# A change to a kernel

A Trainium2 kernel in raw Bass. Each change is traced through the code before it is run; then its result is given, and at the end why.

## The inputs

The reference program's inputs, by name, type and shape:

~~~text
x: float32 [3125, 256]
src: int32 [53125]
dst: int32 [53125]
edge_attr_10: float32 [53125, 10]
edge_attr_4: float32 [53125, 4]
edge_weight: float32 [53125]
L0_gnn_w_00_0: float32 [64, 64]
L0_gnn_w_11_0: float32 [64, 64]
L0_gnn_w_01_1: float32 [64, 64]
L0_gnn_w_10_1: float32 [64, 64]
L0_gnn_fc_w1: float32 [10, 64]
L0_gnn_fc_w2: float32 [64, 1]
L1_gnn_W1: float32 [512, 512]
L1_gnn_b1: float32 [512]
L1_gnn_W2: float32 [512, 256]
L1_gnn_b2: float32 [256]
L2_gnn_W: float32 [256, 256]
L2_gnn_att_src: float32 [8, 32]
L2_gnn_att_dst: float32 [8, 32]
L2_gnn_bias: float32 [256]
L2_gnn_ln_gamma: float32 [256]
L2_gnn_ln_beta: float32 [256]
L3_gnn_epsilon: float32 [1, 1]
L3_gnn_w1: float32 [512, 256]
L3_gnn_b1: float32 [512]
L3_gnn_g1: float32 [512]
L3_gnn_beta1: float32 [512]
L3_gnn_w2: float32 [256, 512]
L3_gnn_b2: float32 [256]
L3_gnn_g2: float32 [256]
L3_gnn_beta2: float32 [256]
~~~

## The kernel

This version passes the check below. Parts that the changes do not touch are left out, as marked.

~~~python
from contextlib import ExitStack
import numpy as np
import concourse.bass as bass
import concourse.mybir as mybir
F32 = mybir.dt.float32
I32 = mybir.dt.int32
ALU = mybir.AluOpType
ACT = mybir.ActivationFunctionType
AX = mybir.AxisListType
DVE_ONLY = (mybir.EngineType.DVE,)
PE_ONLY = (mybir.EngineType.PE,)
SP_ONLY = (mybir.EngineType.SP,)
P = 128
# ... lines 14 to 17 left out
U = 8
NT = 440
assert NT % U == 0 and NT * P >= E + NW * (P - 1)
ER = 125
EC = E // ER
MUL = 64
HID = 512
HEADS, CH = 8, 32
RB, RS = 10, 12
EG = -(-EC // RS)
EB = 4
assert ER * EC == E and EG % EB == 0
REC = 7
SRC, DST, EWT, COEF = 0, 1, 2, 3
A0 = 5 * P
ACCW = A0 + 4
FAR = 1.0e6
BIG = 1.0e30
EPS = 1e-5
SLOPE = 0.2
C_RAD = float(np.float32(1.679177) / 8.0 / np.sqrt(2.0 * MUL) / 4.0)
def wait_at_least(eng, sem, value):
    if not isinstance(value, int) or value > 0:
        eng.wait_ge(sem, value)
def wait_alone(eng, sem, value, waited):
    if not isinstance(value, int) or value > 0:
        eng.wait_ge(sem, value)
        eng.sem_inc(waited, 1)
def over_tiles(eng, step):
    for u in range(U):
        step(u, u, 0)
    with eng.Fori(1, NT // U) as it:
        for u in range(U):
            step(it * U + u, u, it)
def over_bodies(eng, count, step):
    step(0)
    with eng.Fori(1, count) as it:
        step(it)
def over_windows(eng, step):
    step(0, 0, 0)
    step(1, 1, 0)
    with eng.Fori(1, NW // 2) as i:
# ... lines 60 to 65 stand in the diff
    def link(self, ins):
        ins.then_inc(self.sem, 1)
        self.at = self.at + 1
        self.eng.wait_ge(self.sem, self.at)
def one(ap):
    return ap.rearrange("p a f -> p (a f)")
def gnn_kernel(nc, x, src, dst, attr10, attr4, ew, w00, w11, w01, w10, fc1, fc2, W1, b1, W2, b2,
               gW, att_s, att_d, gbias, ggam, gbet, eps3, w1, b31, g1, be1, w2, b32, g2, be2, out):
    with ExitStack() as ctx:
        def sb(name, shape, dt=F32):
            return ctx.enter_context(nc.sbuf_tensor(name, shape, dt))
        def sem(name):
            return ctx.enter_context(nc.semaphore(name))
        rec_d = nc.dram_tensor("rec_d", (E + P, REC), F32, kind="Internal").ap()
        tab0 = nc.dram_tensor("tab0", (N, D), F32, kind="Internal").ap()
        tab1 = nc.dram_tensor("tab1", (N, HID), F32, kind="Internal").ap()
        tab2 = nc.dram_tensor("tab2", (N, D + HEADS), F32, kind="Internal").ap()
        tab2a = nc.dram_tensor("tab2a", (N, HEADS), F32, kind="Internal").ap()
        tab3 = nc.dram_tensor("tab3", (N, D), F32, kind="Internal").ap()
        xs = sb("xs", [P, NW, D])
        accf = sb("acc", [P, NW * HID + 8 * HID])
        acc0 = accf[:, 0:NW * ACCW].rearrange("p (w f) -> p w f", f=ACCW)
        acc = accf[:, 0:NW * HID].rearrange("p (w f) -> p w f", f=HID)
        wbig = accf[:, NW * HID:]
        big = sb("big", [P, NW * HID])
        ring = sb("ring", [P, U, HID])
        rec = sb("rec", [P, NT, REC])
        w128 = sb("w128", [P, NT])
        plan = sb("plan", [P, NT + 2 * U], I32)
        first = plan[0:1, 0:NT]
        win = plan[32:33, :]
# ... lines 97 to 102 stand in the diff
        turned = sb("turned", [P, 2, A0])
        ident = sb("ident", [P, P])
        iota_n = sb("iota_n", [P, P])
        iota_i = sb("iota_i", [P, P], I32)
        ones = sb("ones", [P, P])
        st = sb("st", [P, NW, 6])
        mean = sb("mean", [P, NW])
        var = sb("var", [P, NW])
        rstd = sb("rstd", [P, NW])
        nbias = sb("nbias", [P, NW])
        tmpw = sb("tmpw", [P, NW])
        epsc = sb("epsc", [P, 1])
        wts = sb("wts", [P, 5 * D + 16])
        rows = ring[:, 2:5, :].rearrange("p u f -> p (u f)")
        ps = ctx.enter_context(nc.psum_tensor("ps", [P, 8, 512], F32))
        def by_window(table):
            return table[0:(NW - 1) * P, :].rearrange("(w p) f -> p w f", p=P)
        def store_rows(eng, table, w, rows_ap, s):
            if isinstance(w, int) and w == NW - 1:
                eng.dma_start(table[w * P:N, :], rows_ap[0:LAST, :]).then_inc(s, 16)
            else:
                eng.dma_start(table[bass.ds(w * P, P), :], rows_ap).then_inc(s, 16)
        a10 = big[0:ER, 0:EG * RS * RB]
        o = EG * RS * RB
        a4 = big[0:ER, o:o + EC * 4]; o += EC * 4
        ewn = big[0:ER, o:o + EC]; o += EC
        srci = big[0:ER, o:o + EC].bitcast(I32); o += EC
        dsti = big[0:ER, o:o + EC].bitcast(I32); o += EC
        recn = big[0:ER, o:o + EC * REC].rearrange("p (j c) -> p j c", c=REC); o += EC * REC
        assert o <= NW * HID
        o = 0
        dstf = accf[0:ER, o:o + EC]; o += EC
        junk = accf[0:ER, o:o + EC]; o += EC
        rad = accf[0:ER, o:o + EG * RS]; o += EG * RS
        blk = accf[0:ER, o:o + EB * RS * RB]; o += EB * RS * RB
        blkT = accf[0:RS * RB, o:o + EB * P]; o += EB * P
        hid = accf[:, o:o + EB * RS // 2 * P]; o += EB * RS // 2 * P
        cnt = accf[0:ER, o:o + NW + 1]; o += NW + 1
        S = accf[:, o:o + NW + 1]; o += NW + 1
        cw = accf[:, o:o + NW]; o += NW
        cwi = accf[:, o:o + NW].bitcast(I32); o += NW
        Tc = accf[:, o:o + NW]; o += NW
        zz = accf[:, o:o + NW]; o += NW
# ... lines 146 to 166 left out
        with nc.Block() as block:
# ... lines 168 to 192 left out
            def _(dve):
# ... lines 194 to 210 left out
                dve.tensor_copy(iota_n[:, :], iota_i[:, :])
                dve.tensor_copy(tile_f, tile_i).then_inc(s_dve, 1)
                dve.wait_ge(s_dve, 2)
                dve.tensor_scalar(i128, tile_f, 128.0, None, ALU.mult)
# ... lines 215 to 223 left out
        with nc.Block() as block:
            @block.vector
            def _(dve):
# ... lines 227 to 242 left out
                ch.link(dve.tensor_scalar(Dl, Tc, -128.0, None, ALU.mult))
# ... lines 244 to 246 left out
                ch.link(dve.tensor_tensor(dgo, Tc, ident[:, 0:NW], ALU.mult))
                ch.link(dve.tensor_reduce(Tcol, dgo, AX.X, ALU.add))
                ch.link(dve.tensor_tensor(dgo, cw, ident[:, 0:NW], ALU.mult))
                ch.link(dve.tensor_reduce(dcol, dgo, AX.X, ALU.add))
                ch.link(dve.tensor_scalar(dlb, ones[:, :], dcol, None, ALU.mult))
# ... lines 252 to 257 left out
                dve.tensor_scalar(win[0:1, U:U + NT], w128[32:33, :], 1.0 / P, None, ALU.mult).then_inc(s_plan, 1)
                def body(it):
# ... lines 260 to 265 left out
                    dve.tensor_scalar(rad[:, bass.ds(it * (EB * RS), EB * RS)], ps[0:ER, 7, 0:EB * RS],
                                      C_RAD, None, ALU.mult).then_inc(s_radk, 1)
                over_bodies(dve, nB, body)
                dve.wait_ge(s_radk, nB)
                dve.tensor_tensor(recn[:, :, COEF:COEF + 4], a4.rearrange("p (j c) -> p j c", c=4),
                                  rad[:, 0:EC].rearrange("p (j o) -> p j o", o=1).to_broadcast([ER, EC, 4]),
                                  ALU.mult).then_inc(s_recr, 1)
# ... lines 273 to 305 left out
            def _(act):
                def body(it):
                    for q in range(6):
                        act.wait_ge(s_h, it * 6 + q + 1)
                        v = ps[:, 1 + q, :].rearrange("p (b e) -> p b e", e=P)[:, :, 0:ER]
                        act.activation(hid[:, 512 * q:512 * (q + 1)].rearrange("p (b e) -> p b e", e=P)[:, :, 0:ER],
                                       v, ACT.Silu, scale=float(1.0 / np.sqrt(10.0))).then_inc(s_silu, 1)
# ... lines 313 to 321 left out
        def combine(dve, k, width):
# ... lines 323 to 327 left out
            ch.link(dve.tensor_scalar(mean[:, :], mean[:, :], 0.5, None, ALU.mult))
            ch.link(dve.tensor_scalar(tmpw[:, :], tmpw[:, :], 0.5, None, ALU.mult))
            ch.link(dve.tensor_tensor(tmpw[:, :], tmpw[:, :], tmpw[:, :], ALU.mult))
            ch.link(dve.tensor_tensor(var[:, :], qe, qo, ALU.add))
            ch.link(dve.tensor_scalar(var[:, :], var[:, :], 1.0 / width, None, ALU.mult))
# ... lines 333 to 335 left out
            ch.link(dve.tensor_tensor(nbias[:, :], mean[:, :], rstd[:, :], ALU.mult))
            dve.tensor_scalar(nbias[:, :], nbias[:, :], -1.0, None, ALU.mult).then_inc(s_ready, 1)
        def norm_stats(dve, k, view):
            with dve.Fori(0, NW) as w:
                dve.bn_stats(one(st[:, bass.ds(w, 1), :]), one(view[:, bass.ds(w, 1), :])).then_inc(s_bn, 1)
# ... lines 341 to 345 left out
        hn = big[:, 0:NW * D].rearrange("p (w f) -> p w f", f=D)
# ... lines 347 to 349 left out
        with nc.Block() as block:
            @block.vector
            def _(dve):
                norm_stats(dve, nm, xs)
                def put(t, half, m, k, scale):
                    o_ = wB[MUL * half:MUL * (half + 1), t, :]
                    o_ = o_[:, 0:MUL] if m is None else o_[:, MUL:].rearrange("p (o m) -> p o m", m=3)[:, :, m]
                    return dve.tensor_scalar(o_, w0raw[MUL * half:MUL * (half + 1), 0, MUL * k:MUL * (k + 1)],
                                             scale, None, ALU.mult)
# ... lines 359 to 362 left out
                for m in range(3):
                    put(2 + m, 0, m, 2, 1.0)
                    last = put(2 + m, 1, None, 1, float(np.float32(1.0 / np.sqrt(3.0))))
                last.then_inc(s_wl, 1)
                dve.wait_ge(s_wl, 1)
            @block.scalar
            def _(act):
                norm_root(act, nm)
                def step(w, u, i):
                    i = one(xs[:, bass.ds(w, 1), :])
                    o_ = one(hn[:, bass.ds(w, 1), :])
                    sc, bi = rstd[:, bass.ds(w, 1)], nbias[:, bass.ds(w, 1)]
                    act.activation(o_[:, 0:MUL], i[:, 0:MUL], ACT.Relu, bias=bi, scale=sc)
                    act.activation(o_[:, MUL:].rearrange("p (m o) -> p o m", m=3),
                                   i[:, MUL:].rearrange("p (o m) -> p o m", m=3),
                                   ACT.Relu, bias=bi, scale=sc).then_inc(s_h0, 1)
                over_windows(act, step)
            @block.gpsimd
            def _(pool):
                pool.memset(accf[:, 0:NW * ACCW], 0.0).then_inc(s_z0, 1)
                pool.wait_ge(s_z0, 1)
            @block.sync
            def _(sp):
                sp.wait_ge(s_h0, NW)
                sp.dma_start(by_window(tab0), hn[:, 0:NW - 1, :]).then_inc(s_t0, 16)
                sp.dma_start(tab0[(NW - 1) * P:N, :], hn[0:LAST, NW - 1, :]).then_inc(s_t0, 16)
                sp.wait_ge(s_t0, 32)
        s_g = [sem(f"gathered_{u}") for u in range(U)]
        s_idx = sem("sources")
        s_dl = sem("local_destinations")
        def gather_rows(pool, table, width, s_free, pas, s_rec=None):
            g0 = 16 * (NT // U) * pas
            def step(n, u, it):
                if u == 0 and s_rec is not None:
                    pool.wait_ge(s_rec, (it + 1) * (16 * U))
                if u % 4 == 0:
                    for k in range(4):
                        wait_at_least(pool, s_g[u + k], g0 + it * 16)
                    pool.tensor_copy(idx[:, u:u + 4], rec[:, bass.ds(n, 4), SRC]).then_inc(s_idx, 1)
                    wait_alone(pool, s_idx, pas * 2 * (NT // U) + it * 2 + u // 4 + 1, waited)
                wait_alone(pool, s_free, n + 1 - U, waited)
                pool.indirect_dma_start(ring[:, u, 0:width], None, table,
                                        bass.IndirectOffsetOnAxis(idx[:, u:u + 1], 0)).then_inc(s_g[u], 16)
            over_tiles(pool, step)
            for u in range(U):
                pool.wait_ge(s_g[u], g0 + 16 * (NT // U))
        def window_values(eng_only, n, lag):
            _, v = nc.values_load_multi_w_load_instructions(
                win[0:1, bass.ds(n + (U - lag), U)], engines=eng_only, min_val=0, max_val=NW - 1,
                skip_runtime_bounds_check_because="the plan clamps the window")
            return v
        def local_dst(dve, n, it, pas, s_oh, made):
            wait_at_least(dve, s_oh, made)
            dve.tensor_tensor(dl[:, :], rec[:, bass.ds(n, U), DST], w128[:, bass.ds(n, U)], ALU.subtract).then_inc(s_dl, 1)
# ... lines 417 to 426 stand in the diff
                with sp.Fori(0, NT // U) as it:
                    _, v = nc.values_load_multi_w_load_instructions(
                        first[0:1, bass.ds(it * U, U)], engines=SP_ONLY, min_val=0, max_val=E,
                        skip_runtime_bounds_check_because="the plan clamps the first edge")
                    for u in range(U):
                        sp.dma_start(rec[:, bass.ds(it * U + u, 1), :].rearrange("p a f -> p (a f)"),
                                     rec_d[bass.ds(v[u], P), :]).then_inc(s_rec, 16)
                    wait_alone(sp, s_rec, (it + 1) * (16 * U), waited)
            @block.gpsimd
            def _(pool):
                gather_rows(pool, tab0, D, s_acc, pas, s_rec)
            @block.scalar
            def _(act):
                def step(n, u, it):
                    if u == 0:
                        act.wait_ge(s_rec, (it + 1) * (16 * U))
                        wait_at_least(act, s_ohk, n)
# ... lines 444 to 452 stand in the diff
            def _(dve):
                state = {}
# ... lines 455 to 482 stand in the diff
                    mm(ps[:, b, 0:D], k[:, 0, :], h, start=True, stop=True)
                    for m in range(1, 4):
                        o_ = ps[:, b, D + P * (m - 1):D + P * m] if m < 3 else ps[:, b + 1, 0:P]
                        mm(o_, k[:, m, :], h4[:, 0:m + 1:m, :], start=True, stop=True)
                    mm(ps[:, b + 1, P:P + 1], oh[:, u, :], ones[:, 0:1], start=True, stop=True).then_inc(s_mm, 1)
                over_tiles(pe, step)
        deg = sb("deg", [P, NW])
        s_cp, s_tp, s_tk, s_mm, s_x, s_deg = sems("p0", "sums_kept", "turned", "turned_kept", "products", "added", "degree")
        with nc.Block() as block:
            @block.scalar
            def _(act):
                def step(w, u, i):
                    wait_at_least(act, s_tp, w - 1)
                    act.activation(stage[:, u, 0:A0], one(acc0[:, bass.ds(w, 1), 0:A0]), ACT.Copy).then_inc(s_cp, 1)
                over_windows(act, step)
            @block.tensor
            def _(pe):
                def step(w, u, i):
                    pe.wait_ge(s_cp, w + 1)
                    wait_at_least(pe, s_tk, w - 1)
                    for t in range(5):
                        last = nc.tensor.transpose(ps[:, 2 * u + t // 4, P * (t % 4):P * (t % 4 + 1)],
                                                   stage[:, u, P * t:P * (t + 1)], ident[:, :])
                    last.then_inc(s_tp, 1)
                    pe.wait_ge(s_tk, w + 1)
                    wait_at_least(pe, s_x, w - 1)
                    for t in range(5):
                        last = nc.tensor.matmul(ps[:, 4 + u, 0:D], turned[:, u, P * t:P * (t + 1)], wB[:, t, :],
                                                start=(t == 0), stop=(t == 4))
                    last.then_inc(s_mm, 1)
                over_windows(pe, step)
            @block.vector
            def _(dve):
                dve.tensor_copy(deg[:, :], acc0[:, :, A0]).then_inc(s_deg, 1)
                def step(w, u, i):
                    dve.wait_ge(s_tp, w + 1)
                    wait_at_least(dve, s_mm, w - 1)
                    dve.tensor_copy(turned[:, u, :], ps[:, 2 * u:2 * u + 2, :].rearrange("p b f -> p (b f)")[:, 0:A0]).then_inc(s_tk, 1)
                    dve.wait_ge(s_mm, w + 1)
                    xw = one(xs[:, bass.ds(w, 1), :])
                    dve.tensor_tensor(xw, xw, ps[:, 4 + u, 0:D], ALU.add).then_inc(s_x, 1)
# ... lines 524 to 530 left out
        V = big[:, :].rearrange("p (w f) -> p w f", f=HID)
        rdeg = sb("rdeg", [P, NW])
# ... lines 533 to 538 left out
        s_w, s_wd, s_h, s_t, s_tk, s_mm, s_uk, s_vk, s_st, s_z = sems(
            "n1", "weights", "difference", "rows", "turned", "turned_kept", "products", "u_kept",
            "v_kept", "stored", "cleared")
        s_st = [s_st, sem("n1_stored_1")]
        with nc.Block() as block:
# ... lines 544 to 556 left out
            def _(dve):
# ... lines 558 to 562 left out
                dve.reciprocal(rdeg[:, :], rdeg[:, :]).then_inc(s_wd, 1)
                def step(w, u, i):
                    dve.wait_ge(s_t, w + 1)
                    wait_at_least(dve, s_mm, w - 1)
                    dve.tensor_copy(turned[:, u, 0:D], ps[:, u, 0:D]).then_inc(s_tk, 1)
                    dve.wait_ge(s_mm, w + 1)
                    dve.tensor_tensor(one(V[:, bass.ds(w, 1), :]), ps[:, 4 + u, :], b1r, ALU.add).then_inc(s_vk, 1)
                over_windows(dve, step)
                dve.wait_ge(s_wd, 3)
            @block.scalar
            def _(act):
                norm_root(act, nm)
                def keep(w, u, i):
                    act.wait_ge(s_mm, w + 1)
                    wait_at_least(act, s_st[u], i * 16)
                    act.activation(ring[:, u, :], ps[:, 2 + u, :], ACT.Copy).then_inc(s_uk, 1)
                def step(w, u, i):
                    wait_at_least(act, s_t, w - 1)
                    act.activation(stage[:, u, 0:D], one(xs[:, bass.ds(w, 1), :]), ACT.Relu,
                                   bias=nbias[:, bass.ds(w, 1)], scale=rstd[:, bass.ds(w, 1)]).then_inc(s_h, 1)
                    if not isinstance(w, int) or w >= 1:
                        keep(w - 1, 1 - u, i - 1 + u)
                over_windows(act, step)
                keep(NW - 1, 0, NW // 2)
            @block.gpsimd
            def _(pool):
                accumulate_clear(pool, s_z, HID)
            @block.tensor
            def _(pe):
                pe.wait_ge(s_wd, 1)
                def step(w, u, i):
                    pe.wait_ge(s_h, w + 1)
                    wait_at_least(pe, s_tk, w - 1)
                    for k in range(2):
                        last = nc.tensor.transpose(ps[:, u, P * k:P * (k + 1)], stage[:, u, P * k:P * (k + 1)], ident[:, :])
                    last.then_inc(s_t, 1)
                    pe.wait_ge(s_tk, w + 1)
                    wait_at_least(pe, s_uk, w - 1)
                    wait_at_least(pe, s_vk, w - 1)
                    for b, weights in ((2, W1r[:, 2:4, :]), (4, Wd)):
                        for k in range(2):
                            last = nc.tensor.matmul(ps[:, b + u, :], turned[:, u, P * k:P * (k + 1)], weights[:, k, :],
# ... lines 605 to 612 stand in the diff
        pas = 1
        g0 = 16 * (NT // U) * pas
        with nc.Block() as block:
            @block.gpsimd
            def _(pool):
                gather_rows(pool, tab1, HID, s_za, pas)
            @block.scalar
            def _(act):
                def relu(m, u):
                    act.wait_ge(s_za, m + 1)
                    z = turned[:, u % 2, 0:HID]
                    act.activation(z, z, ACT.Relu).then_inc(s_z, 1)
                def step(n, u, it):
                    act.wait_ge(s_t, n + 1)
                    wait_at_least(act, s_x, n - 1)
                    act.activation(ohk[:, u % 2, 0, :], ps[:, u % 2, 0:P], ACT.Copy).then_inc(s_tk, 1)
                    if lagged(n, 1):
                        relu(n - 1, (u - 1) % U)
                over_tiles(act, step)
                relu(NT - 1, U - 1)
            @block.vector
            def _(dve):
                state = {}
                def hidden(m, u, it):
                    dve.wait_ge(s_x, m + 1)
                    dve.wait_ge(s_g[u], g0 + 16 + it * 16)
                    wait_at_least(dve, s_q, m - 1)
                    dve.tensor_tensor(turned[:, u % 2, 0:HID], ps[:, 2 + u % 2, :], ring[:, u, :], ALU.add).then_inc(s_za, 1)
                def add(m, u):
                    dve.wait_ge(s_q, m + 1)
                    wait_at_least(dve, s_acc, m)
                    a = one(acc[:, bass.ds(state["w"][(u + 3) % U], 1), 0:HID])
                    dve.tensor_tensor(a, a, ps[:, 4 + u % 2, :], ALU.add).then_inc(s_acc, 1)
                def step(n, u, it):
                    if u == 0:
                        local_dst(dve, n, it, pas, s_oh, n)
                        state["w"] = window_values(DVE_ONLY, n, 3)
                    wait_at_least(dve, s_q, n + 1 - U)
                    dve.tensor_scalar(oh[:, u, :], iota_n[:, :], dl[:, u:u + 1], None, ALU.is_equal).then_inc(s_oh, 1)
                    if lagged(n, 1):
                        hidden(n - 1, (u - 1) % U, it if u else it - 1)
                    if lagged(n, 3):
# ... lines 655 to 657 left out
                state["w"] = window_values(DVE_ONLY, NT, 3)
# ... lines 659 to 661 left out
            def _(pe):
                state = {}
                def products(m, u):
                    pe.wait_ge(s_z, m + 1)
                    wait_at_least(pe, s_acc, m - 1)
                    nc.tensor.matmul(ps[:, 4 + u % 2, :], oh[:, u, :], turned[:, u % 2, 0:HID],
                                     start=True, stop=True).then_inc(s_q, 1)
                def step(n, u, it):
                    if u == 0:
                        state["w"] = window_values(PE_ONLY, n, 0)
                    pe.wait_ge(s_oh, n + 1)
                    wait_at_least(pe, s_tk, n - 1)
                    nc.tensor.transpose(ps[:, u % 2, 0:P], oh[:, u, :], ident[:, :]).then_inc(s_t, 1)
                    if lagged(n, 2):
                        products(n - 2, (u - 2) % U)
                    pe.wait_ge(s_tk, n + 1)
                    wait_at_least(pe, s_za, n - 1)
                    nc.tensor.matmul(ps[:, 2 + u % 2, :], ohk[:, u % 2, 0, :], one(V[:, bass.ds(state["w"][u], 1), :]),
                                     start=True, stop=True).then_inc(s_x, 1)
                over_tiles(pe, step)
                products(NT - 2, U - 2)
                products(NT - 1, U - 1)
        s_cp, s_tp, s_tk, s_mm, s_t1, s_x = sems("p1", "sums_kept", "turned", "turned_kept", "products", "biased", "added")
        s_w = sem("p1_rows")
        with nc.Block() as block:
# ... lines 687 to 691 left out
            def _(act):
                def step(w, u, i):
                    wait_at_least(act, s_tp, w - 1)
                    act.activation(stage[:, u, 0:HID], one(acc[:, bass.ds(w, 1), 0:HID]), ACT.Copy).then_inc(s_cp, 1)
                over_windows(act, step)
            @block.tensor
            def _(pe):
                def step(w, u, i):
                    pe.wait_ge(s_cp, w + 1)
                    wait_at_least(pe, s_tk, w - 1)
                    for t in range(4):
                        last = nc.tensor.transpose(ps[:, u, P * t:P * (t + 1)], stage[:, u, P * t:P * (t + 1)], ident[:, :])
                    last.then_inc(s_tp, 1)
                    pe.wait_ge(s_tk, w + 1)
                    wait_at_least(pe, s_t1, w - 1)
                    for t in range(4):
                        last = nc.tensor.matmul(ps[:, 4 + u, 0:D], turned[:, u, P * t:P * (t + 1)], W2r[:, t, :],
                                                start=(t == 0), stop=(t == 3))
                    last.then_inc(s_mm, 1)
                over_windows(pe, step)
            @block.vector
            def _(dve):
                dve.wait_ge(s_w, 16)
                def step(w, u, i):
                    dve.wait_ge(s_tp, w + 1)
                    wait_at_least(dve, s_mm, w - 1)
                    dve.tensor_copy(turned[:, u, 0:HID], ps[:, u, :]).then_inc(s_tk, 1)
                    dve.wait_ge(s_mm, w + 1)
                    dve.scalar_tensor_tensor(ring[:, 0, 0:D], b2r, deg[:, bass.ds(w, 1)], ps[:, 4 + u, 0:D],
                                             ALU.mult, ALU.add).then_inc(s_t1, 1)
                    dve.wait_ge(s_t1, w + 1)
                    xw = one(xs[:, bass.ds(w, 1), :])
                    dve.scalar_tensor_tensor(xw, ring[:, 0, 0:D], rdeg[:, bass.ds(w, 1)], xw,
                                             ALU.mult, ALU.add).then_inc(s_x, 1)
                over_windows(dve, step)
                dve.wait_ge(s_x, NW)
        GA = D + 2 * HEADS
        gWa = wts[:, 0:2 * GA].rearrange("p (k f) -> p k f", k=2)
        attr_ = rows[:, 0:2 * D].rearrange("p (s f) -> p s f", s=2)
        h2 = big[:, 0:NW * GA].rearrange("p (w f) -> p w f", f=GA)
        MA = sb("MA", [P, NW, 2 * HEADS])
        Mx = sb("Mx", [P, NW, HEADS])
        sm = sb("sm", [P, NW, HEADS])
        nm = 2
        s_w, s_wa, s_ch, s_h, s_t, s_tk, s_mm, s_vk, s_st, s_z = sems(
            "n2", "weights", "scores_weights", "chain", "rows", "turned", "turned_kept", "products",
            "rows_kept", "stored", "cleared")
        with nc.Block() as block:
            @block.sync
            def _(sp):
# ... lines 742 to 744 left out
                def step(w, u, i):
                    sp.wait_ge(s_vk, w + 1)
                    store_rows(sp, tab2, w, one(h2[:, bass.ds(w, 1), 0:D + HEADS]), s_st)
                    store_rows(sp, tab2a, w, one(h2[:, bass.ds(w, 1), D:D + HEADS]), s_st)
# ... lines 749 to 751 left out
            def _(dve):
# ... lines 753 to 755 left out
                for k in range(2):
                    for s in range(2):
                        ch.link(dve.tensor_tensor(turned[:, 0, 0:D], gWa[:, k, 0:D], attr_[:, s, :], ALU.mult))
# ... lines 759 to 761 left out
                def step(w, u, i):
                    dve.wait_ge(s_t, w + 1)
                    wait_at_least(dve, s_mm, w - 1)
                    dve.tensor_copy(turned[:, u, 0:D], ps[:, u, 0:D]).then_inc(s_tk, 1)
                    dve.wait_ge(s_mm, w + 1)
                    dve.tensor_copy(one(h2[:, bass.ds(w, 1), :]), ps[:, 2 + u, 0:GA]).then_inc(s_vk, 1)
# ... lines 768 to 770 left out
            def _(act):
                norm_root(act, nm)
                def step(w, u, i):
                    wait_at_least(act, s_t, w - 1)
                    act.activation(stage[:, u, 0:D], one(xs[:, bass.ds(w, 1), :]), ACT.Relu,
                                   bias=nbias[:, bass.ds(w, 1)], scale=rstd[:, bass.ds(w, 1)]).then_inc(s_h, 1)
# ... lines 777 to 781 left out
            def _(pe):
                pe.wait_ge(s_wa, 1)
                def step(w, u, i):
                    pe.wait_ge(s_h, w + 1)
                    wait_at_least(pe, s_tk, w - 1)
                    for k in range(2):
                        last = nc.tensor.transpose(ps[:, u, P * k:P * (k + 1)], stage[:, u, P * k:P * (k + 1)], ident[:, :])
                    last.then_inc(s_t, 1)
                    pe.wait_ge(s_tk, w + 1)
                    wait_at_least(pe, s_vk, w - 1)
                    for k in range(2):
                        last = nc.tensor.matmul(ps[:, 2 + u, 0:GA], turned[:, u, P * k:P * (k + 1)], gWa[:, k, :],
                                                start=(k == 0), stop=(k == 1))
                    last.then_inc(s_mm, 1)
# ... lines 796 to 804 left out
        fl = ohk[:, 0, 0, :]
        mt = ohk[:, 0, 1, 0:TH]
        s_oh, s_as, s_dx, s_t, s_tk, s_set, s_ch, s_fl, s_ft, s_fk, s_mm, s_m1, s_m2, s_mx = sems(
            "m2", "onehots", "scores", "dst", "turned", "turned_kept", "set", "chain", "last",
            "turned_back", "back_kept", "products", "absent", "maximum", "merged")
# ... lines 810 to 813 left out
        with nc.Block() as block:
# ... lines 815 to 818 left out
            def _(act):
                def body(it):
# ... lines 821 to 823 left out
                    act.activation(as8.rearrange("p (u h) -> p u h", u=U), ring[:, :, 0:HEADS], ACT.Copy).then_inc(s_as2, U)
# ... lines 825 to 828 left out
                    act.activation(stage[0:TH, 1, 0:2 * P], ps[0:TH, 0, 0:2 * P], ACT.Copy).then_inc(s_tk, 1)
                    act.wait_ge(s_ft, it + 1)
                    act.activation(fl.rearrange("p (u s h) -> p s u h", s=2, h=HEADS),
                                   ps[:, 1, 0:2 * TH].rearrange("p (s u h) -> p s u h", s=2, h=HEADS),
                                   ACT.Copy).then_inc(s_fk, 1)
                over_bodies(act, nI, body)
            @block.vector
            def _(dve):
# ... lines 837 to 839 left out
                def body(it):
                    local_dst(dve, it * U, it, pas, s_oh, it)
                    wait_at_least(dve, s_t, it)
                    dve.tensor_copy(dlx.rearrange("p (u h) -> p u h", u=U),
                                    dl[:, :].rearrange("p (u o) -> p u o", o=1).to_broadcast([P, U, HEADS])).then_inc(s_dx, 1)
                    wait_at_least(dve, s_mm, it)
                    for u in range(U):
                        last = dve.tensor_scalar(oh[:, u, :], iota_n[:, :], dl[:, u:u + 1], None, ALU.is_equal)
                    last.then_inc(s_oh, 1)
# ... lines 849 to 852 left out
                    ch.link(dve.tensor_scalar(rst[:, 1:P], lst[:, 0:P - 1], -BIG, None, ALU.mult))
                    ch.link(dve.tensor_tensor_scan(run, rst, aT, -BIG, ALU.add, ALU.max))
                    dve.tensor_tensor(run, run, lst, ALU.mult).then_inc(s_fl, 1)
                    v = window_values(DVE_ONLY, it * U, 0)
                    dve.wait_ge(s_mm, it + 1)
                    p4 = ps[:, 2, 0:2 * TH].rearrange("p (u s h) -> p u s h", s=2, h=HEADS)
                    m3 = mt.rearrange("p (u h) -> p u h", u=U)
                    dve.tensor_scalar(m3, p4[:, :, 1, :], BIG, -BIG, ALU.mult, ALU.add).then_inc(s_m1, 1)
# ... lines 861 to 863 left out
                    for u in range(U):
                        m = one(Mx[:, bass.ds(v[u], 1), :])
# ... lines 866 to 871 left out
                ch.link(dve.scalar_tensor_tensor(MA[:, :, 0:HEADS], sm[:, :, :], SLOPE, sm[:, :, :], ALU.mult, ALU.max))
                ch.link(dve.tensor_copy(MA[:, :, HEADS:], h2[:, :, D + HEADS:GA]))
            @block.tensor
            def _(pe):
                def body(it):
# ... lines 877 to 886 left out
                    pe.wait_ge(s_oh, it + 1)
                    wait_at_least(pe, s_m2, it)
                    for u in range(U):
                        last = nc.tensor.matmul(ps[:, 2, 16 * u:16 * u + 16], oh[:, u, :], fl[:, 16 * u:16 * u + 16],
                                                start=True, stop=True)
                    last.then_inc(s_mm, 1)
                over_bodies(pe, nI, body)
        GQ = D + HEADS
        msg = sb("msg", [P, 2, GQ])
        ee = sb("ee", [P, 4, HEADS])
        s_oh, s_t, s_tk, s_x, s_ch, s_e, s_p, s_m, s_q, s_acc = sems(
            "e2", "onehot", "turned", "turned_kept", "expanded", "chain", "exponent", "weights",
            "message", "products", "added")
        pas = 3
        g0 = 16 * (NT // U) * pas
        with nc.Block() as block:
# ... lines 903 to 906 left out
            def _(act):
# ... lines 908 to 911 left out
                def step(n, u, it):
                    act.wait_ge(s_t, n + 1)
                    wait_at_least(act, s_x, n - 1)
                    act.activation(ohk[:, u % 2, 0, :], ps[:, u % 2, 0:P], ACT.Copy).then_inc(s_tk, 1)
                    if lagged(n, 1):
# ... lines 917 to 920 left out
            def _(dve):
                state = {}
                def exponent(m, u, it):
# ... lines 924 to 929 left out
                    ch.link(dve.scalar_tensor_tensor(e, e, SLOPE, e, ALU.mult, ALU.max))
                    ch.link(dve.tensor_tensor(e, e, x2[:, 0:HEADS], ALU.subtract))
                    dve.tensor_scalar(e, e, 0.0, None, ALU.min).then_inc(s_e, 1)
                def message(m, u):
                    dve.wait_ge(s_p, m + 1)
                    p = msg[:, u % 2, D:GQ].rearrange("p (h o) -> p h o", o=1).to_broadcast([P, HEADS, CH])
                    dve.tensor_tensor(msg[:, u % 2, 0:D].rearrange("p (h c) -> p h c", c=CH),
                                      ring[:, u, 0:D].rearrange("p (h c) -> p h c", c=CH), p, ALU.mult).then_inc(s_m, 1)
                def add(m, u):
                    dve.wait_ge(s_q, m + 1)
                    wait_at_least(dve, s_acc, m)
                    a = one(acc[:, bass.ds(state["w"][(u + 4) % U], 1), 0:GQ])
                    dve.tensor_tensor(a, a, ps[:, 4 + u % 2, 0:GQ], ALU.add).then_inc(s_acc, 1)
                def step(n, u, it):
                    if u == 0:
                        local_dst(dve, n, it, pas, s_oh, n)
                        state["w"] = window_values(DVE_ONLY, n, 4)
                    wait_at_least(dve, s_q, n + 1 - U)
                    dve.tensor_scalar(oh[:, u, :], iota_n[:, :], dl[:, u:u + 1], None, ALU.is_equal).then_inc(s_oh, 1)
                    if lagged(n, 1):
                        exponent(n - 1, (u - 1) % U, it if u else it - 1)
                    if lagged(n, 2):
                        message(n - 2, (u - 2) % U)
                    if lagged(n, 4):
# ... lines 954 to 958 left out
                state["w"] = window_values(DVE_ONLY, NT, 4)
# ... lines 960 to 962 left out
            def _(pe):
                state = {}
                def products(m, u):
                    pe.wait_ge(s_m, m + 1)
                    wait_at_least(pe, s_acc, m - 1)
                    nc.tensor.matmul(ps[:, 4 + u % 2, 0:GQ], oh[:, u, :], msg[:, u % 2, :], start=True, stop=True).then_inc(s_q, 1)
                def step(n, u, it):
                    if u == 0:
                        state["w"] = window_values(PE_ONLY, n, 0)
                    pe.wait_ge(s_oh, n + 1)
                    wait_at_least(pe, s_tk, n - 1)
                    nc.tensor.transpose(ps[:, u % 2, 0:P], oh[:, u, :], ident[:, :]).then_inc(s_t, 1)
                    if lagged(n, 3):
                        products(n - 3, (u - 3) % U)
                    pe.wait_ge(s_tk, n + 1)
                    wait_at_least(pe, s_e, n - 1)
                    nc.tensor.matmul(ps[:, 2 + u % 2, 0:2 * HEADS], ohk[:, u % 2, 0, :],
                                     one(MA[:, bass.ds(state["w"][u], 1), :]), start=True, stop=True).then_inc(s_x, 1)
                over_tiles(pe, step)
                for k in (3, 2, 1):
                    products(NT - k, U - k)
# ... lines 984 to 991 left out
        s_w, s_ch, s_s, s_p, s_n = sems("p2", "rows", "chain", "self_exponent", "self_weight", "normed")
        with nc.Block() as block:
# ... lines 994 to 999 left out
            def _(act):
# ... lines 1001 to 1003 left out
                with act.Fori(0, NW) as w:
                    ow = one(o2[:, bass.ds(w, 1), :])
                    act.activation(ow, ow, ACT.Identity, bias=nbias[:, bass.ds(w, 1)],
                                   scale=rstd[:, bass.ds(w, 1)]).then_inc(s_n, 1)
            @block.vector
            def _(dve):
                ch = Chain(dve, s_ch)
                ch.link(dve.tensor_tensor(sm[:, :, :], h2[:, :, D:D + HEADS], h2[:, :, D + HEADS:GA], ALU.add))
                ch.link(dve.scalar_tensor_tensor(sm[:, :, :], sm[:, :, :], SLOPE, sm[:, :, :], ALU.mult, ALU.max))
# ... lines 1013 to 1017 left out
                ch.link(dve.tensor_tensor(heads(h2[:, :, 0:D]), heads(h2[:, :, 0:D]), per_head(sm[:, :, :]), ALU.mult))
                ch.link(dve.tensor_tensor(o2, o2, h2[:, :, 0:D], ALU.add))
                ch.link(dve.tensor_tensor(heads(o2), heads(o2), per_head(den), ALU.mult))
# ... lines 1021 to 1024 left out
                ch.link(dve.tensor_tensor(o2, o2, over_w(gg), ALU.mult))
# ... lines 1026 to 1031 left out
        epsn = sb("epsn", [P, 1])
        nm = 4
        s_w, s_t, s_tk, s_h, s_st, s_z = sems(
            "n3", "weights", "turned", "turned_kept", "rows", "stored", "cleared")
        with nc.Block() as block:
# ... lines 1037 to 1055 left out
            def _(pe):
                pe.wait_ge(s_w, 48)
                for g in range(2):
                    for r in range(4):
                        last = nc.tensor.transpose(ps[:, 2 * g, P * r:P * (r + 1)], w1n[:, r, P * g:P * (g + 1)], ident[:, :])
                    last.then_inc(s_t, 1)
                    for k in range(2):
                        for r in range(2):
                            c = P * (2 * g + k)
                            last = nc.tensor.transpose(ps[:, 2 * g + 1, D * k + P * r:D * k + P * (r + 1)],
                                                       w2n[:, r, c:c + P], ident[:, :])
                    last.then_inc(s_t, 1)
            @block.scalar
            def _(act):
                norm_root(act, nm)
                with act.Fori(0, NW) as w:
                    act.activation(one(hn[:, bass.ds(w, 1), :]), one(xs[:, bass.ds(w, 1), :]), ACT.Relu,
                                   bias=nbias[:, bass.ds(w, 1)], scale=rstd[:, bass.ds(w, 1)]).then_inc(s_h, 1)
# ... lines 1074 to 1076 left out
        ew8 = dl
        s_oh, s_q, s_acc, s_ew = sems("e3", "onehot", "products", "added", "weights")
        pas = 4
        g0 = 16 * (NT // U) * pas
        with nc.Block() as block:
            @block.gpsimd
            def _(pool):
                gather_rows(pool, tab3, D, s_acc, pas)
            @block.vector
            def _(dve):
                state = {}
                def add(m, u):
                    dve.wait_ge(s_q, m + 1)
                    wait_at_least(dve, s_acc, m)
                    a = one(acc[:, bass.ds(state["w"][(u + 2) % U], 1), 0:D])
                    dve.tensor_tensor(a, a, ps[:, u % 2, 0:D], ALU.add).then_inc(s_acc, 1)
                def step(n, u, it):
                    if u == 0:
                        wait_at_least(dve, s_oh, n)
                        dve.tensor_copy(co[:, :, 0], rec[:, bass.ds(n, U), EWT])
                        local_dst(dve, n, it, pas, s_oh, n)
                        state["w"] = window_values(DVE_ONLY, n, 2)
                    wait_at_least(dve, s_q, n + 1 - U)
                    dve.tensor_scalar(oh[:, u, :], iota_n[:, :], dl[:, u:u + 1], co[:, u, 0:1],
                                      ALU.is_equal, ALU.mult).then_inc(s_oh, 1)
                    if lagged(n, 2):
                        add(n - 2, (u - 2) % U)
                over_tiles(dve, step)
                state["w"] = window_values(DVE_ONLY, NT, 2)
# ... lines 1106 to 1108 left out
            def _(pe):
                def step(n, u, it):
                    pe.wait_ge(s_oh, n + 1)
                    pe.wait_ge(s_g[u], g0 + 16 + it * 16)
                    wait_at_least(pe, s_acc, n - 1)
                    nc.tensor.matmul(ps[:, u % 2, 0:D], oh[:, u, :], ring[:, u, 0:D], start=True, stop=True).then_inc(s_q, 1)
# ... lines 1115 to 1117 left out
        s_w, s_g0, s_t, s_tk, s_mm, s_y = sems("p3", "rows", "combined", "turned", "turned_kept", "products", "biased")
        with nc.Block() as block:
# ... lines 1120 to 1125 left out
            def _(dve):
                def biased(w, u):
                    dve.wait_ge(s_mm, w + 1)
                    yw = one(y1[:, bass.ds(w, 1), :])
# ... lines 1130 to 1132 left out
                def step(w, u, i):
                    wait_at_least(dve, s_t, w - 1)
                    dve.scalar_tensor_tensor(stage[:, u, 0:D], one(hn[:, bass.ds(w, 1), :]), epsn[:, 0:1],
                                             one(acc[:, bass.ds(w, 1), 0:D]), ALU.mult, ALU.add).then_inc(s_g0, 1)
                    if lagged(w, 1):
# ... lines 1138 to 1143 left out
            def _(act):
                def step(w, u, i):
                    act.wait_ge(s_t, w + 1)
                    wait_at_least(act, s_mm, w - 1)
                    act.activation(turned[:, u, 0:D], ps[:, u, 0:D], ACT.Copy).then_inc(s_tk, 1)
# ... lines 1149 to 1151 left out
            def _(pe):
                def step(w, u, i):
                    pe.wait_ge(s_g0, w + 1)
                    wait_at_least(pe, s_tk, w - 1)
                    for k in range(2):
                        last = nc.tensor.transpose(ps[:, u, P * k:P * (k + 1)], stage[:, u, P * k:P * (k + 1)], ident[:, :])
                    last.then_inc(s_t, 1)
                    pe.wait_ge(s_tk, w + 1)
                    wait_at_least(pe, s_y, w - 1)
                    for k in range(2):
                        last = nc.tensor.matmul(ps[:, 2 + u, :], turned[:, u, P * k:P * (k + 1)], w1T[:, k, :],
                                                start=(k == 0), stop=(k == 1))
                    last.then_inc(s_mm, 1)
# ... lines 1165 to 1167 left out
        s_w, s_n, s_ga, s_be, s_r, s_t, s_tk, s_mm, s_y = sems(
            "q3", "rows", "normed", "scaled", "shifted", "relu", "turned", "turned_kept", "products", "biased")
        with nc.Block() as block:
# ... lines 1171 to 1176 left out
            def _(act):
                def norm(w, u):
                    wait_at_least(act, s_t, w - 1)
                    act.activation(stage[:, u, 0:HID], one(y1[:, bass.ds(w, 1), :]), ACT.Identity,
                                   bias=nbias[:, bass.ds(w, 1)], scale=rstd[:, bass.ds(w, 1)]).then_inc(s_n, 1)
# ... lines 1182 to 1184 left out
                def step(w, u, i):
                    norm(w, u)
                    if lagged(w, 1):
# ... lines 1188 to 1192 left out
            def _(dve):
                def turn(w, u):
                    dve.wait_ge(s_t, w + 1)
                    wait_at_least(dve, s_mm, w - 1)
                    dve.tensor_copy(turned[:, u, 0:HID], ps[:, u, :]).then_inc(s_tk, 1)
                def biased(w, u):
                    dve.wait_ge(s_mm, w + 1)
                    yw = one(y2[:, bass.ds(w, 1), :])
# ... lines 1201 to 1203 left out
                def step(w, u, i):
                    s_ = stage[:, u, 0:HID]
                    dve.wait_ge(s_n, w + 1)
                    dve.tensor_tensor(s_, s_, r1, ALU.mult).then_inc(s_ga, 1)
                    dve.wait_ge(s_ga, w + 1)
                    dve.tensor_tensor(s_, s_, r2, ALU.add).then_inc(s_be, 1)
                    if lagged(w, 1):
                        turn(w - 1, 1 - u)
                    if lagged(w, 2):
# ... lines 1213 to 1220 left out
            def _(pe):
                def turn(w, u):
                    pe.wait_ge(s_r, w + 1)
                    wait_at_least(pe, s_tk, w - 1)
                    for k in range(4):
                        last = nc.tensor.transpose(ps[:, u, P * k:P * (k + 1)], stage[:, u, P * k:P * (k + 1)], ident[:, :])
                    last.then_inc(s_t, 1)
                def products(w, u):
                    pe.wait_ge(s_tk, w + 1)
                    wait_at_least(pe, s_y, w - 1)
                    for k in range(4):
                        last = nc.tensor.matmul(ps[:, 2 + u, 0:D], turned[:, u, P * k:P * (k + 1)], w2T[:, k, :],
                                                start=(k == 0), stop=(k == 3))
                    last.then_inc(s_mm, 1)
                def step(w, u, i):
                    turn(w, u)
                    if lagged(w, 1):
                        products(w - 1, 1 - u)
                over_windows(pe, step)
                products(NW - 1, 0)
        s_n, s_ga, s_be, s_o, s_out = sems("o3", "normed", "scaled", "shifted", "final", "stored")
        with nc.Block() as block:
            @block.scalar
            def _(act):
                with act.Fori(0, NW) as w:
                    yw = one(y2[:, bass.ds(w, 1), :])
                    act.activation(yw, yw, ACT.Identity, bias=nbias[:, bass.ds(w, 1)],
                                   scale=rstd[:, bass.ds(w, 1)]).then_inc(s_n, 1)
            @block.vector
            def _(dve):
                def final(w):
                    yw, xw = one(y2[:, bass.ds(w, 1), :]), one(xs[:, bass.ds(w, 1), :])
                    dve.wait_ge(s_n, w + 1)
                    dve.tensor_tensor(yw, yw, c1, ALU.mult).then_inc(s_ga, 1)
# ... lines 1255 to 1261 left out
            def _(sp):
                def step(w, u, i):
                    sp.wait_ge(s_o, w + 1)
                    store_rows(sp, out, w, one(xs[:, bass.ds(w, 1), :]), s_out)
# ... lines 1266 to 1286 left out
~~~

## The check

Each version is built for the chip and then run in the instruction-level simulator with its race detector on. The run must end, and the outputs must be finite and agree with the reference within bounds. A version can fail by a data race, a semaphore race, a deadlock, NaN or inf, wrong values, a read of memory that it has not written, or a refusal by the build. The simulator fills memory that was never written with NaN and refuses most reads of bytes that still belong to an earlier tile.

## Change 1, to the kernel above

~~~diff
--- before.py
+++ after.py
@@ -60,6 +60,8 @@
         step(i * 2, 0, i)
         step(i * 2 + 1, 1, i)
     step(NW - 1, 0, NW // 2)
+def lagged(n, lag):
+    return not isinstance(n, int) or n >= lag
 class Chain:
     def __init__(self, eng, sem, at=0):
         self.eng, self.sem, self.at = eng, sem, at
@@ -97,6 +99,7 @@
         idx = sb("idx", [P, U], I32)
         dl = sb("dl", [P, U])
         co = sb("co", [P, U, 4])
+        c0t = sb("c0t", [P, U])
         oh = sb("oh", [P, U, P])
         ohk = sb("ohk", [P, 2, 4, P])
         stage = sb("stage", [P, 2, ACCW])
@@ -417,10 +420,11 @@
             dve.wait_ge(s_dl, pas * (NT // U) + 1 + it)
         def sems(L, *names):
             return [sem(f"{L}_{k}") for k in names]
-        s_rec, s_co, s_oh, s_ohk, s_mm, s_acc = sems(
-            "e0", "records", "coef", "onehot", "scaled", "products", "added")
+        s_rec, s_co, s_c0, s_oh, s_o0, s_ohk, s_mm, s_acc = sems(
+            "e0", "records", "coef", "coef0", "onehot", "scaled0", "scaled", "products", "added")
         pas = 0
         g0 = 16 * (NT // U) * pas
+        ohc = big[:, 0:4 * 4 * P].rearrange("p (b k n) -> p b k n", b=4, k=4)
         with nc.Block() as block:
             @block.sync
             def _(sp):
@@ -444,9 +448,9 @@
                         act.activation(co[:, :, :], rec[:, bass.ds(n, U), COEF:COEF + 4], ACT.Copy).then_inc(s_co, 1)
                         act.wait_ge(s_co, it + 1)
                     act.wait_ge(s_oh, n + 1)
-                    wait_at_least(act, s_mm, n - 1)
-                    for k in range(4):
-                        last = act.activation(ohk[:, u % 2, k, :], oh[:, u, :], ACT.Copy, scale=co[:, u, k:k + 1])
+                    wait_at_least(act, s_mm, n - 3)
+                    for k in range(1, 4):
+                        last = act.activation(ohc[:, u % 4, k, :], oh[:, u, :], ACT.Copy, scale=co[:, u, k:k + 1])
                     last.then_inc(s_ohk, 1)
                 over_tiles(act, step)
             @block.vector
@@ -455,28 +459,35 @@
                 def add(m, u):
                     dve.wait_ge(s_mm, m + 1)
                     wait_at_least(dve, s_acc, m)
-                    a = one(acc0[:, bass.ds(state["w"][(u + 1) % U], 1), 0:A0 + 1])
-                    p = ps[:, 2 * (u % 2):2 * (u % 2) + 2, :].rearrange("p b f -> p (b f)")[:, 0:A0 + 1]
+                    a = one(acc0[:, bass.ds(state["w"][(u + 3) % U], 1), 0:A0 + 1])
+                    p = ps[:, 2 * (u % 4):2 * (u % 4) + 2, :].rearrange("p b f -> p (b f)")[:, 0:A0 + 1]
                     dve.tensor_tensor(a, a, p, ALU.add).then_inc(s_acc, 1)
                 def step(n, u, it):
                     if u == 0:
                         dve.wait_ge(s_rec, (it + 1) * (16 * U))
+                        wait_at_least(dve, s_o0, n)
                         local_dst(dve, n, it, pas, s_oh, n)
-                        state["w"] = window_values(DVE_ONLY, n, 1)
-                    wait_at_least(dve, s_mm, n + 1 - U)
+                        dve.tensor_copy(c0t[:, :], rec[:, bass.ds(n, U), COEF]).then_inc(s_c0, 1)
+                        dve.wait_ge(s_c0, it + 1)
+                        state["w"] = window_values(DVE_ONLY, n, 3)
+                    wait_at_least(dve, s_mm, n - 3)
                     dve.tensor_scalar(oh[:, u, :], iota_n[:, :], dl[:, u:u + 1], None, ALU.is_equal).then_inc(s_oh, 1)
-                    if not isinstance(n, int) or n >= 1:
-                        add(n - 1, (u - 1) % U)
+                    dve.tensor_scalar(ohc[:, u % 4, 0, :], iota_n[:, :], dl[:, u:u + 1], c0t[:, u:u + 1],
+                                      ALU.is_equal, ALU.mult).then_inc(s_o0, 1)
+                    if lagged(n, 3):
+                        add(n - 3, (u - 3) % U)
                 over_tiles(dve, step)
-                state["w"] = window_values(DVE_ONLY, NT, 1)
-                add(NT - 1, U - 1)
+                state["w"] = window_values(DVE_ONLY, NT, 3)
+                for k in (3, 2, 1):
+                    add(NT - k, U - k)
             @block.tensor
             def _(pe):
                 def step(n, u, it):
+                    pe.wait_ge(s_o0, n + 1)
                     pe.wait_ge(s_ohk, n + 1)
                     pe.wait_ge(s_g[u], g0 + 16 + it * 16)
-                    wait_at_least(pe, s_acc, n - 1)
-                    k, b = ohk[:, u % 2], 2 * (u % 2)
+                    wait_at_least(pe, s_acc, n - 3)
+                    k, b = ohc[:, u % 4], 2 * (u % 4)
                     h = ring[:, u, 0:D]
                     h4 = h.rearrange("p (m o) -> p m o", m=4)
                     mm = nc.tensor.matmul
@@ -605,8 +616,6 @@
                                                     start=(k == 0), stop=(k == 1))
                     last.then_inc(s_mm, 1)
                 over_windows(pe, step)
-        def lagged(n, lag):
-            return not isinstance(n, int) or n >= lag
         s_oh, s_t, s_tk, s_x, s_za, s_z, s_q, s_acc = sems(
             "e1", "onehot", "turned", "turned_kept", "expanded", "hidden_sum", "hidden",
             "products", "added")
~~~

### Trace

1. The diff, in order.
   - Hunk 1 adds `lagged(n, lag)` at module level.
   - Hunk 2 adds SBUF tensor `c0t`, [P, U] F32.
   - Hunk 3 adds semaphores `s_c0` and `s_o0`, and a view `ohc` of `big[:, 0:2048]` as [P, 4, 4, P].
   - Hunk 4 (ACT) scales only k = 1..3, into `ohc[:, u % 4]`, and waits `s_mm` at n-3.
   - Hunk 5 (DVE) writes `c0t` and `ohc[:, u % 4, 0, :]`. It reads PSUM banks 2(u%4) and the next one, delays `add` to lag 3, and moves the window index.
   - The same hunk (PE) waits `s_o0`, waits `s_acc` at n-3, and uses `ohc` and four bank pairs.
   - Hunk 6 removes the inner `lagged`.

2. Names. Had the inner `lagged` remained, the closures in e0 would have met a local name not yet bound. It is removed, and the module function has the same body, so e0 and later passes both resolve. `sems` receives eight names after the prefix and eight targets unpack them.

3. Space and operands. `c0t` adds 32 bytes per partition. `tensor_scalar` with `dl[:, u:u+1]` and `c0t[:, u:u+1]` has two pointer scalars, both F32. The Trainium skill (DVE scalar operands) requires that two pointer scalars share a dtype, which holds. Every operand starts at partition 0. `ohc` spans 4·4·128 = 2048 floats. `big` has NW·512, and its earlier contents a10, a4, recn and others must fit in it by the assert. With NT = 440 the design is for tens of thousands of edges, so NW far exceeds 4.

4. Does `big[:, 0:2048]` still hold live bytes when e0 starts? Its last printed use is `hn`, read by two DMAs to `tab0`. The sync engine waits `s_t0` 32 before that block ends, so both have landed. The next use is `V` in n1, written in a later block. In p0 the SBUF tensors read are `stage`, `turned`, `ident`, `wB`, `acc0` and `xs`. The binding of `wB` is in left-out lines; `wts` at 5·D+16 fits its five D-wide slices, and no printed line places it in `big`. Inside e0 the gathers write `ring` and the records go to `rec`. No conflict is shown.

5. Is an `ohc` slot overwritten while PE reads it? ACT at n = 4 waits `s_mm` 1, so the products of tile 0, slot 0, are complete. DVE at n = 4 has the same wait before either of its writes. At n = 0..3 there is no wait and the slots are fresh. At n = 8 both wait for 5, hence tile 4, slot 0. At n = 439 both wait for 436, hence tile 435, slot 3. The increment sits on the last matmul of the tile, and the TensorE page says matmuls complete in program order. ACT writes k = 1..3 and DVE writes k = 0, so their bytes are disjoint.

6. Does PE see all four planes? It waits `s_o0` n+1 for k = 0 and `s_ohk` n+1 for k = 1..3. The degree matmul also reads `oh[:, u, :]`. ACT incremented `s_ohk` only after waiting `s_oh` n+1, so that write is ordered too. Reuse of `oh` at n needs tile n-8 complete; `s_mm` at n-3 proves n-4. ACT's read of `oh` for n-8 precedes `s_ohk`, which precedes those products.

7. `c0t` and `dl`. At u = 0, DVE waits `s_rec` 128(it+1), so the coefficients of this group have landed. It waits `s_o0` ≥ n, so every second `tensor_scalar` that read the old `dl` and `c0t` is complete. `local_dst` also waits `s_oh` ≥ n. After the `c0t` copy comes `dve.wait_ge(s_c0, it + 1)`: 1 for the first group, 2 at n = 8, 55 at n = 432. `local_dst` waits `s_dl` likewise. This matters, since the Vector page warns that a same-engine pointer scalar can be stale without a semaphore. The waits supply it.

8. PSUM. D = 256, so tile n fills bank b with 256+128+128 columns and bank b+1 with 128+1, b = 2(n%4), at most banks 6 and 7. PE at n = 4 waits `s_acc` 1: `add(0)` has finished reading banks 0 and 1. At n = 439 it waits 436: `add(435)` is done, same pair 6 and 7. While DVE reads tile m, PE may reach at most m+3, always another pair. ACT does not touch PSUM here. Each matmul is a complete product with start=True, so clearing bits of neighbouring columns loses nothing.

9. Window index. With lag 3, v[j] is the window of tile n0-3+j. For m = n0-3+u, `add` gets (u-3)%U and uses ((u-3)+3)%U = u, which is correct. At n = 3, `add(0)` uses v[3] = tile 0. At n = 8, `add(5)` uses the newly loaded v[0] = tile 5. In the tail, `add(437, 5)` uses v[0], `add(438, 6)` v[1], `add(439, 7)` v[2], loaded from NT-3. The read runs to column NT+12 of a plan NT+16 wide. The lead read starts at column 5; the pad writes are in left-out lines, but pass 3 with lag 4 already reads column 4 onward from `win`, and the old tail read reached NT+14. Adds number 437 + 3 = 440.

10. Is there a cycle? DVE at n waits for products n-4. Those need `add(n-8)`, issued at DVE step n-5, and one-hots of step n-4. `add(n-3)` needs products n-3, which need `add(n-7)` from step n-4, ACT tile n-3, and its gather. That gather waits `s_acc` ≥ n-10, so `add(n-11)`, issued at step n-8. ACT tile n-3 waits products n-7. Every requirement lies earlier. At n = 3: products 0 need `s_o0` 1, `s_ohk` 1 and gather 0, all free of later steps. The tail adds need products 437..439; the last needs `s_acc` 436, met by `add(435)` at DVE step 438.

11. Ring reuse and the accumulator. The gather into slot u waits `s_acc` n-7, so add n-8 and therefore its products are over. Each `add` waits `s_acc` ≥ m, so two updates of one window are ordered. `s_c0`, `s_o0`, `s_oh` and `s_acc` are each incremented by DVE alone, so no foreign increment can meet a wait.

12. Values: (iota == dl)·coef equals the old one-hot scaled by coef 0, in fp32; the orders of matmuls and adds are unchanged. The riskiest new access is DVE's write of `ohc[:, u % 4, 0, :]` in reused `big` while PE lags behind; `wait_at_least(dve, s_mm, n - 3)` closes it. No fault was found, so the forecast is a pass, with residual risk in the left-out bindings.

Verdict before the run: it passes the check (chance of passing: 91 in 100).

### Result

The version passed the check.

## Why change 1 passed

A near version was refused by the build:

~~~text
AssertionError: ran out of SBUF while allocating tensor msg (dt.float32[128, 2, 264]); need 2112B, have 1408B (base=227936, top=229344)
  line 1292, in kernel: gnn_kernel(nc, *args, out)
  line 903, in gnn_kernel: msg = sb("msg", [P, 2, GQ])
  line 78, in sb: return ctx.enter_context(nc.sbuf_tensor(name, shape, dt))
~~~

From that version to this one:

~~~diff
--- before.py
+++ after.py
@@ -102,5 +102,5 @@
         c0t = sb("c0t", [P, U])
         oh = sb("oh", [P, U, P])
-        ohk = sb("ohk", [P, 4, 4, P])
+        ohk = sb("ohk", [P, 2, 4, P])
         stage = sb("stage", [P, 2, ACCW])
         turned = sb("turned", [P, 2, A0])
@@ -425,4 +425,5 @@
         pas = 0
         g0 = 16 * (NT // U) * pas
+        ohc = big[:, 0:4 * 4 * P].rearrange("p (b k n) -> p b k n", b=4, k=4)
         with nc.Block() as block:
             @block.sync
@@ -450,5 +451,5 @@
                     wait_at_least(act, s_mm, n - 3)
                     for k in range(1, 4):
-                        last = act.activation(ohk[:, u % 4, k, :], oh[:, u, :], ACT.Copy, scale=co[:, u, k:k + 1])
+                        last = act.activation(ohc[:, u % 4, k, :], oh[:, u, :], ACT.Copy, scale=co[:, u, k:k + 1])
                     last.then_inc(s_ohk, 1)
                 over_tiles(act, step)
@@ -465,6 +466,6 @@
                     if u == 0:
                         dve.wait_ge(s_rec, (it + 1) * (16 * U))
+                        wait_at_least(dve, s_o0, n)
                         local_dst(dve, n, it, pas, s_oh, n)
-                        wait_at_least(dve, s_o0, n)
                         dve.tensor_copy(c0t[:, :], rec[:, bass.ds(n, U), COEF]).then_inc(s_c0, 1)
                         dve.wait_ge(s_c0, it + 1)
@@ -472,5 +473,5 @@
                     wait_at_least(dve, s_mm, n - 3)
                     dve.tensor_scalar(oh[:, u, :], iota_n[:, :], dl[:, u:u + 1], None, ALU.is_equal).then_inc(s_oh, 1)
-                    dve.tensor_scalar(ohk[:, u % 4, 0, :], iota_n[:, :], dl[:, u:u + 1], c0t[:, u:u + 1],
+                    dve.tensor_scalar(ohc[:, u % 4, 0, :], iota_n[:, :], dl[:, u:u + 1], c0t[:, u:u + 1],
                                       ALU.is_equal, ALU.mult).then_inc(s_o0, 1)
                     if lagged(n, 3):
@@ -487,5 +488,5 @@
                     pe.wait_ge(s_g[u], g0 + 16 + it * 16)
                     wait_at_least(pe, s_acc, n - 3)
-                    k, b = ohk[:, u % 4], 2 * (u % 4)
+                    k, b = ohc[:, u % 4], 2 * (u % 4)
                     h = ring[:, u, 0:D]
                     h4 = h.rearrange("p (m o) -> p m o", m=4)
~~~

The four-deep ring of scaled one-hots had to find room. The near version widened `ohk` to `[P, 4, 4, P]`, which is 8192 bytes per partition against 4096 for `[P, 2, 4, P]`. The build then stopped at `msg = sb("msg", [P, 2, GQ])`: 2112 bytes needed, 1408 left, so 704 short. That rule comes from the message.

This version keeps the two-deep `ohk`, and `ohc = big[:, 0:4 * 4 * P]` takes its 2048 floats from storage that already exists. The 4096 bytes returned leave 3392 after `msg`, ample for the printed `ee` (128) and `epsn` (4).

Borrowing `big` is sound because its printed earlier reader, the store of `hn` to `tab0`, ends at `sp.wait_ge(s_t0, 32)`, and `V` takes `big` only in later blocks. Slot reuse is held by `wait_at_least(act, s_mm, n - 3)` and the same wait on DVE. PSUM reuse is held by `wait_at_least(pe, s_acc, n - 3)`.

The near version also had `wait_at_least(dve, s_o0, n)` after `local_dst`, which rewrites `dl`. Nothing printed there waited for the second `tensor_scalar` to finish reading `dl`. The build stopped first, so that order was not run.

On a chip. No chip run of this version is shown, and a pass in the simulator leaves that open.

The trace in hindsight. The forecast was right. Steps 4 and 5 decided it: the old contents of `big` are finished with, and each `ohc` slot waits for the products of four tiles earlier. Recounted: at n = 439 the wait of 436 covers tile 435, slot 3; the tail window read ends at column NT+12; group n = 432 waits `s_c0` for 55; the adds total 440. Step 3 counted only the 32 bytes of `c0t` and did not see how tight SBUF is; the near message shows a doubled `ohk` would not fit. Its claim that NW far exceeds 4 was a guess. The binding of `wB` in step 4 and the pad writes of `win` in step 9 rested on left-out lines; the pass settles these for the simulator.

To carry over. When a ring is deepened inside a borrowed buffer, check that the buffer's earlier readers have finished, that its next user comes later, and that every writer of a slot waits for that slot's last reader. When it is deepened by a new allocation instead, count its bytes against tensors allocated much later too.
